# A change to a kernel

A Trainium2 kernel in raw Bass. Each change is traced through the code before it is run; then its result is given, and at the end why.

## The inputs

The reference program's inputs, by name, type and shape:

~~~text
x: float32 [32, 64, 1024]
itok_B_0_15: int32 [32]
L0_cond_weights: float32 [16, 64, 64]
L0_ffn_w_gate: float32 [8, 341, 128]
L0_ffn_w_up: float32 [8, 341, 128]
L0_ffn_w_down: float32 [8, 128, 341]
~~~

## The kernel

This version passes the check below. Parts that the changes do not touch are left out, as marked.

~~~python
from contextlib import ExitStack
import concourse.bass as bass
from concourse import mybir
ALU = mybir.AluOpType
ACT = mybir.ActivationFunctionType
F32 = mybir.dt.float32
F16 = mybir.dt.float16
BF16 = mybir.dt.bfloat16
I32 = mybir.dt.int32
AX = mybir.AxisListType
P = 128
TOK = 256
SUB = TOK // P
TRIPLES = [(1, 2, 3), (1, 4, 5), (1, 7, 6), (2, 4, 6), (2, 5, 7), (3, 4, 7), (3, 6, 5)]
GAM = (1, -1, 1, 1)
TAU = (-1, 1, -1, -1)
G2 = (-1, 1)
T2 = (-1, 1)
def octonion_signs():
    s = {(0, 0): 1}
    for i in range(1, 8):
        s[0, i] = 1
        s[i, 0] = 1
        s[i, i] = -1
    for a, b, c in TRIPLES:
        for x, y in ((a, b), (b, c), (c, a)):
            s[x, y] = 1
            s[y, x] = -1
    return [[s[i ^ k, i] for i in range(8)] for k in range(8)]
RHO = (1, 1, 1, 1, 1, 1, 1, -1)
KAPPA = (1, 1, 1, -1, 1, 1, 1, 1)
F_SIGN = {(0, 0): (1, 1, -1, 1), (0, 1): (1, -1, -1, -1), (1, 0): (-1, 1, 1, -1), (1, 1): (1, 1, -1, -1)}
def parity(n):
    return -1 if bin(n).count("1") % 2 else 1
def weight(*terms):
    return tuple(sorted(terms))
def plan():
    e = octonion_signs()
    part, q, pr, r = {}, {}, {}, {}
    for K in range(4):
        for p in range(4):
            a, b, c, d = e[K][p], e[K][p + 4], e[K + 4][p], e[K + 4][p + 4]
            A = K ^ p
            B = A + 4
            if GAM[K] * a * d == TAU[p]:
                part[K, p] = (A, a)
                r[0, K, p] = (weight((B, b), (A, -a * TAU[p])), p + 4)
                r[1, K, p] = (weight((B, c), (A, -a * GAM[K])), p)
            else:
                part[K, p] = (B, b * TAU[p])
                r[0, K, p] = (weight((A, a), (B, -b * TAU[p])), p)
                r[1, K, p] = (weight((A, d), (B, -b * GAM[K])), p + 4)
    for a in range(2):
        for b in range(2):
            X, Y = part[2 * a, 2 * b], part[2 * a, 2 * b + 1]
            Z, W = part[2 * a + 1, 2 * b], part[2 * a + 1, 2 * b + 1]
            if X[0] == W[0] and G2[a] * X[1] * W[1] == T2[b]:
                q[a, b] = weight(X)
                pr[2 * a, b] = (weight(Y, (X[0], -T2[b] * X[1])), 2 * b + 1)
                pr[2 * a + 1, b] = (weight(Z, (X[0], -G2[a] * X[1])), 2 * b)
            else:
                q[a, b] = weight((Y[0], T2[b] * Y[1]))
                pr[2 * a, b] = (weight(X, (Y[0], -T2[b] * Y[1])), 2 * b)
                pr[2 * a + 1, b] = (weight(W, (Y[0], -G2[a] * Y[1])), 2 * b + 1)
    for K in range(4):
        for h in range(2):
            total = {}
            def add(w, f, i):
                for j, s in w:
                    total[j, i] = total.get((j, i), 0) + s * f
            def add_s(w, f, p):
                add(w, f, p)
                add(w, f * TAU[p], p + 4)
            f = GAM[K] if h else 1
            g = G2[K // 2] if K % 2 else 1
            for b in range(2):
                add_s(q[K // 2, b], f * g, 2 * b)
# ... lines 78 to 99 left out
def build(nc, x, cond, cond_w, w_gate, w_up, w_down, out):
    NB, C, D = x.shape
    H8, D8 = w_gate.shape[1], w_gate.shape[2]
    NT = NB * C // TOK
    BPT = TOK // C
    assert D8 == P and D == 8 * P and 2 * C == P and w_down.shape == (8, P, H8)
    WIN = [0, P, H8 - P]
    DUP = 2 * P - WIN[2]
    NQ = len(WIN)
    CHUNKS = [(K, w) for w in range(NQ) for K in range(4)]
    NC = len(CHUNKS)
    NU = NC // 2
    NR = 2 * NQ
    NOP = 14
    TOP_Y = float(2 ** 14)
    TOP_H = float(2 ** 14)
    SQRT_SHIFT = float(2 ** 64)
    Y_AFTER = {1: 0, 2: 1, 4: 2, 5: 3}
    Y_AFTER_FIRST = {4: 0, 5: 1, 6: 2, 7: 3}
    NORM_AFTER, NORM_AFTER_FIRST = 7, 8
    TURN_AFTER = {1: 0, 2: 1, 3: 2}
    Z_LO_AFTER = {6: 0, 7: 1, 10: 2, 11: 3}
    CORR_AFTER = (4, 5, 6, 7)
    G_AFTER = 6
    Y_PIECES = [slice(0, 4), slice(4, 8), slice(8, 14)]
    NY = len(Y_PIECES)
# ... lines 126 to 132 left out
    NSLOT = len(slots)
    xr = x.rearrange("b c t -> (b c) t")
    outr = out.rearrange("b c t -> (b c) t")
    with ExitStack() as ctx:
        def sb(name, shape, dt):
            return ctx.enter_context(nc.sbuf_tensor(name, shape, dt))
        def sem(name):
            return ctx.enter_context(nc.semaphore(name))
# ... lines 141 to 145 left out
        y_sq = sb("y_sq", [P, 8, TOK], BF16)
        h_op = sb("h_op", [P, NC, 2, 2, TOK], F16)
        z_op = sb("z_op", [P, NR, 2, 4, TOK], F16)
        h_f = sb("h_f", [P, NC, 2, TOK], F32)
        h_pairs = sb("h_pairs", [P, 2, 2, TOK], F32)
        z_f = sb("z_f", [P, 4, TOK], F32)
        x_in = sb("x_in", [P, SUB, D], F32)
        o_sb = sb("o_sb", [P, SUB, D], F32)
        cond_bd = sb("cond_bd", [P, SUB, P], F32)
        q_sb = sb("q_sb", [P, 2, TOK], F32)
# ... lines 156 to 165 left out
        ps = ctx.enter_context(nc.psum_tensor("ps", [P, 8, 512], F32))
# ... lines 167 to 170 left out
        def by_window(ap):
            return ap.rearrange("p (w j d) -> p w j d", w=NQ, j=8)
        raw = [by_window(h_op_f32[:, 0:raw_n]), by_window(h_op_f32[:, raw_n:2 * raw_n])]
        raw_down = z_op_f16.bitcast(F32)[:, 0:8 * H8].rearrange("p (j d) -> p j d", j=8)
        turned_at = NR * 2 * 4 * TOK - 2 * raw_n
        assert turned_at >= 2 * 8 * H8
        gate_t = by_window(z_op_f16[:, turned_at:turned_at + raw_n])
# ... lines 178 to 181 left out
        tern = [by_window(h_f_flat[:, 0:raw_n // 2].bitcast(F16)),
                by_window(h_f_flat[:, raw_n // 2:raw_n].bitcast(F16))]
        tern_down = o_sb[:].rearrange("p a t -> p (a t)")[:, 0:4 * H8].bitcast(F16).rearrange(
            "p (j d) -> p j d", j=8)
        def col(n, w=1):
            return small[:, n:n + w]
# ... lines 188 to 192 left out
        def of_tile(T, n):
            return col(24 + 16 * (T % 2) + n)
        def y_norm2(T):
            return of_tile(T, 0)
        def y_pow(T):
            return of_tile(T, 1)
        def y_down(T):
            return of_tile(T, 2)
        def y_up(T):
            return of_tile(T, 3)
        def h_bound(T):
            return of_tile(T, 4)
        def h_pow(T):
            return of_tile(T, 5)
        def h_up(T):
            return of_tile(T, 6)
        def gate_scale(T):
            return of_tile(T, 7)
        def up_scale(T):
            return of_tile(T, 8)
        def down_scale(T):
            return of_tile(T, 9)
        Q_BANK, Y_BANK = 6, 7
        def bank_r(s, m):
            return ps[:, 3 * s + m, :].rearrange("p (h t) -> p h t", h=2)
        def bank_pr(s):
            return ps[:, 3 * s + 2, :].rearrange("p (m t) -> p m t", m=2)
        bank_q = ps[:, Q_BANK, :].rearrange("p (m t) -> p m t", m=2)
        def bank_y(T, r):
            n = [Y_BANK, 0, 1, 2][r] if T == 0 else Y_BANK
            return ps[:, n, :].rearrange("p (i t) -> p i t", i=2)
        bank_norm = ps[:, Y_BANK, 0:TOK]
        total = ps[:, Q_BANK, 0:1]
        def bank_t(n):
            return ps[:, n, :].bitcast(F16).rearrange("p (j d) -> p j d", j=8)
        def down_banks(s):
            return {"c0": ps[:, 3 * s, :].rearrange("p (k o) -> p k o", k=4),
                    "c1": ps[:, 3 * s + 1, :].rearrange("p (k o) -> p k o", k=4),
                    "u0": ps[:, 3 * s + 2, :].rearrange("p (r h o) -> p r h o", r=2, h=2),
                    "u1": ps[:, Q_BANK + s, :].rearrange("p (r h o) -> p r h o", r=2, h=2)}
        gate_loaded = [sem(f"gate_loaded_{w}") for w in range(NQ)]
        up_loaded = [sem(f"up_loaded_{w}") for w in range(NQ)]
# ... lines 235 to 237 left out
        x_loaded = sem("x_loaded")
        residual_loaded = [sem(f"residual_loaded_{s}") for s in range(SUB)]
        out_stored = [sem(f"out_stored_{s}") for s in range(SUB)]
        ones_set = sem("ones_set")
        ident_set = sem("ident_set")
# ... lines 243 to 264 left out
        y_ready = sem("y_ready")
        q_done = sem("q_done")
        q_copied = sem("q_copied")
        pr_done = sem("pr_done")
        gate_done = sem("gate_done")
        up_done = sem("up_done")
        p_ready = sem("p_ready")
        g_ready = sem("g_ready")
        u_ready = sem("u_ready")
        silu_ready = sem("silu_ready")
        h_ready = sem("h_ready")
        h_hi_ready = sem("h_hi_ready")
        h_copied = sem("h_copied")
        h_lo_ready = sem("h_lo_ready")
        pairs_ready = sem("pairs_ready")
        z_ready = sem("z_ready")
        pairs_ready_dve = sem("pairs_ready_dve")
        z_ready_dve = sem("z_ready_dve")
        z_hi_ready = sem("z_hi_ready")
        z_lo_ready = sem("z_lo_ready")
        down_c_done = sem("down_c_done")
        down_u_done = sem("down_u_done")
        ud_ready = sem("ud_ready")
        wd_ready = sem("wd_ready")
        c_added = sem("c_added")
        w_added = sem("w_added")
        o_ready = sem("o_ready")
        NS = 10
        z_dve = h_f[:, NC - 4:NC, 1, :]
        def z_of(k):
            return z_dve if k == NR - 1 else z_f[:]
        def pair_up(add, k, pairs):
            w, v = divmod(k, 2)
            for r0 in range(2):
                signs = [KAPPA[2 * a + 1 + 4 * v] * parity(r0) for a in range(2)]
                a_runs = [(slice(0, 2), signs[0])] if signs[0] == signs[1] else [
                    (slice(a, a + 1), signs[a]) for a in range(2)]
                for a, sign in a_runs:
                    c = 4 * w + 2 * a.start
                    n = a.stop - a.start
                    op = add(pairs[:, a, r0, :], h_f[:, c:c + 2 * n - 1:2, v, :],
                             h_f[:, c + 1:c + 2 * n:2, v, :], sign)
            return op
        g_blocks = []
        for (h, v), f in F_SIGN.items():
            for r in range(4):
                r1, r0 = divmod(r, 2)
                terms = [(4 * (h ^ v) + 2 * a + (r0 ^ (f[2 * a] != f[2 * a + 1])), f[2 * a] * (1, parity(r1))[a])
                         for a in range(2)]
                g_blocks.append((down_u[:, :, v, r, h, :], tuple(terms)))
        g_of_dve = [b for b in g_blocks if b[1][0][1] < 0 and b[1][1][1] < 0]
        g_of_pool = [b for b in g_blocks if b not in g_of_dve]
        def back_to_outputs(eng, s, r0):
            o = o_sb[:, s, :].rearrange("p (h a b o) -> p h a b o", h=2, a=2, b=2)
            for h in range(2):
                for k0 in range(2):
                    signs = [RHO[4 * h + 2 * k1 + k0] * parity(k0 & r0) for k1 in range(2)]
                    k1_runs = [(slice(0, 2), signs[0])] if signs[0] == signs[1] else [
                        (slice(k1, k1 + 1), signs[k1]) for k1 in range(2)]
                    for k1, sign in k1_runs:
                        dst = o[:, h, k1, k0, :]
                        last = eng.tensor_tensor(dst, dst, wd_sb[:, s, k1, r0, h, :],
                                                 ALU.add if sign > 0 else ALU.subtract)
            return last
        def back(eng, T, s):
            n = SUB * T + s
            eng.wait_ge(c_added, n + 1)
            eng.wait_ge(wd_ready, n + 1)
            back_to_outputs(eng, s, 0).then_inc(w_added, 1)
            eng.wait_ge(w_added, n + 1)
            back_to_outputs(eng, s, 1).then_inc(o_ready, 1)
        block = ctx.enter_context(nc.Block())
        @block.sync
        def _(sp):
            def load_x(T):
                if T > 0:
                    sp.wait_ge(y_done, 4 * T)
                sp.dma_start(x_in[:], xr[T * TOK:(T + 1) * TOK, :].rearrange("(s p) t -> p s t", p=P)
                             ).then_inc(x_loaded, 16)
            def load_cond(T):
                for b in range(BPT):
                    h = b % 2
                    which = sp.value_load(idx_sb[0:1, T * BPT + b:T * BPT + b + 1], min_val=0,
                                          max_val=cond_w.shape[0] - 1)
                    sp.dma_start(cond_bd[C * h:C * h + C, b // 2, C * h:C * h + C],
                                 cond_w[bass.ds(which, 1), :, :].rearrange("a c d -> (a c) d")
                                 ).then_inc(cond_loaded, 16)
            def rows(T, s):
                return slice(T * TOK + s * P, T * TOK + (s + 1) * P)
            def load_residual(T, s):
                if T > 0:
                    sp.wait_ge(out_stored[s], 16 * T)
                sp.dma_start(o_sb[:, s, :], xr[rows(T, s), :]).then_inc(residual_loaded[s], 16)
            def store(T, s):
                sp.wait_ge(o_ready, SUB * T + s + 1)
                sp.dma_start(outr[rows(T, s), :], o_sb[:, s, :]).then_inc(out_stored[s], 16)
            sp.dma_start(idx_sb[:], cond.rearrange("(a b) -> a b", a=1)).then_inc(idx_loaded, 16)
            for w in range(NQ):
                sp.dma_start(raw[0][:, w], w_gate[:, WIN[w]:WIN[w] + P, :].rearrange("j o d -> o j d")
                             ).then_inc(gate_loaded[w], 16)
            load_x(0)
            sp.wait_ge(idx_loaded, 16)
            sp.wait_ge(cond_zeroed, 1)
            load_cond(0)
            for w in range(NQ):
                sp.dma_start(raw[1][:, w], w_up[:, WIN[w]:WIN[w] + P, :].rearrange("j o d -> o j d")
                             ).then_inc(up_loaded[w], 16)
            sp.dma_start(raw_down, w_down.rearrange("j o d -> o j d")).then_inc(down_loaded, 16)
            load_x(1)
            load_cond(1)
            sp.wait_ge(transposed, 3 * NQ)
            for s in range(SUB):
                load_residual(0, s)
            for T in range(NT):
                if T + 2 < NT:
                    load_x(T + 2)
                    load_cond(T + 2)
                for s in range(SUB):
                    store(T, s)
                    if T + 1 < NT:
                        load_residual(T + 1, s)
            for s in range(SUB):
                sp.wait_ge(out_stored[s], 16 * NT)
        @block.gpsimd
        def _(pool):
            pool.memset(ones[:], 1.0).then_inc(ones_set, 1)
            pool.memset(ones_w2[:], 1.0).then_inc(ones_set, 1)
            pool.memset(ident[:], 0.0).then_inc(ones_set, 1)
            pool.memset(cond_bd[:], 0.0).then_inc(cond_zeroed, 1)
            pool.memset(ones_bf[:], 1.0).then_inc(ones_set, 1)
            pool.wait_ge(ones_set, 4)
            pool.memset(ones_w2[0:DUP, :], 0.0).then_inc(ones_set, 1)
            pool.affine_select(out=ident[:], in_=ident[:], compare_op=ALU.not_equal, fill=1.0, base=0,
                               pattern=[[-1, P]], channel_multiplier=1).then_inc(ident_set, 1)
            def signed_add(dst, a, b, sign):
                return pool.tensor_tensor(dst, a, b, ALU.add if sign > 0 else ALU.subtract)
            def sum_y(T):
                pool.wait_ge(y_copied, 4 * T + 4)
                if T > 0:
                    pool.wait_ge(y_ready, NY * T)
                for lo, hi in ((0, 1), (1, 2), (2, 4)):
                    signed_add(y_f[:, 8 + lo:8 + hi], y_f[:, lo:hi], y_f[:, 4 + lo:4 + hi], TAU[lo]
                               ).then_inc(y_summed, 1)
                pool.wait_ge(y_summed, 5 * T + 3)
                for b in range(2):
                    signed_add(y_f[:, 12 + b], y_f[:, 8 + 2 * b], y_f[:, 9 + 2 * b], T2[b]
                               ).then_inc(y_summed, 1)
            assert TAU[2] == TAU[3]
            def round_of_z(T, k):
                n = (NR - 1) * T + k
                pool.wait_ge(h_copied, NC * T + 4 * (k // 2) + 4)
                if n > 0:
                    pool.wait_ge(z_ready, n)
                pair_up(signed_add, k, h_pairs).then_inc(pairs_ready, 1)
                pool.wait_ge(pairs_ready, n + 1)
                if k > 0:
                    pool.wait_ge(z_lo_ready, NR * T + k)
                elif T > 0:
                    pool.wait_ge(z_lo_ready, NR * T)
                signed_add(z_f[:, 0:2], h_pairs[:, 0], h_pairs[:, 1], 1)
                signed_add(z_f[:, 2:4], h_pairs[:, 0], h_pairs[:, 1], -1).then_inc(z_ready, 1)
            def add_terms(dst, get, w):
                (ja, sa), (jb, sb_) = w
                return signed_add(dst, get(ja), get(jb), sb_) if sa > 0 else signed_add(dst, get(jb), get(ja), -1)
            def down_weights():
                pool.wait_ge(turned, 3 * NQ)
                pool.memset(down_t[0:DUP, NQ - 1], 0.0).then_inc(dup_zeroed, 1)
                pool.wait_ge(dup_zeroed, 1)
                pool.wait_ge(slots_built, 2 * NSLOT)
                for r0 in range(2):
                    signed_add(down_pairs[:, :, r0::2, :], down_t[:, :, 0::2, :], down_t[:, :, 1::2, :],
                               parity(r0)).then_inc(down_paired, 1)
                pool.wait_ge(down_paired, 2)
                for dst, w in g_of_pool:
                    add_terms(dst, lambda j: down_pairs[:, :, j, :], w).then_inc(down_g_ready, 1)
            sum_y(0)
            down_weights()
            for T in range(NT):
                if T > 0:
                    for s in range(SUB):
                        back(pool, T - 1, s)
                round_of_z(T, 0)
                round_of_z(T, 1)
                if T + 1 < NT:
                    sum_y(T + 1)
                for k in range(2, NR - 1):
                    round_of_z(T, k)
        @block.scalar
        def _(act):
            def copy_y(T, r):
                act.wait_ge(y_done, 4 * T + r + 1)
                if T > 0:
                    act.wait_ge(y_ready, NY * T)
                act.activation(y_f[:, 2 * r:2 * r + 2, :], bank_y(T, r), ACT.Copy).then_inc(y_copied, 1)
                if T > 0:
                    act.wait_ge(norm_done, T)
                act.activation(y_sq[:, 2 * r:2 * r + 2, :], bank_y(T, r), ACT.Square).then_inc(y_squared, 1)
            def y_hi(T):
                act.wait_ge(scales_set, NS * (T + 1))
                if T > 0:
                    act.wait_ge(pr_done, NC * T)
                    act.wait_ge(up_done, NC * T)
                for i, ops in enumerate(Y_PIECES):
                    if i == NY - 1:
                        act.wait_ge(y_summed, 5 * T + 5)
                    act.activation(y_op[:, ops, 0, :], y_f[:, ops], ACT.Copy, scale=y_up(T)
                                   ).then_inc(y_hi_ready, 1)
            def split_h(T, c):
                n, s = NC * T + c, c % 2
                act.wait_ge(h_ready, n + 1)
                if T > 0 and c == 0:
                    act.wait_ge(down_u_done, SUB * T)
                if T == 0 and c == 0:
                    act.wait_ge(tern_ready, 2)
                    act.wait_ge(transposed, 2 * NQ)
                act.activation(h_op[:, c, :, 0, :], bank_r(s, 0), ACT.Copy).then_inc(h_hi_ready, 1)
                if T > 0 and c % 4 == 0:
                    act.wait_ge(pairs_ready, (NR - 1) * (T - 1) + min(2 * (c // 4) + 2, NR - 1))
                    if c == NC - 4:
                        act.wait_ge(z_lo_ready, NR * T)
                act.activation(h_f[:, c], bank_r(s, 0), ACT.Copy).then_inc(h_copied, 1)
            def z_hi(T, k):
                if k == NR - 1:
                    act.wait_ge(z_ready_dve, T + 1)
                else:
                    act.wait_ge(z_ready, (NR - 1) * T + k + 1)
                if T == 0 and k == 0:
                    act.wait_ge(tern_ready, 2 + NQ)
# ... lines 493 to 498 left out
            def chunk(T, c):
                n, u, s = NC * T + c, NU * T + c // 2, c % 2
                if s == 0:
                    act.wait_ge(q_done, u + 1)
                    if n > 0:
                        act.wait_ge(p_ready, n)
                    act.activation(q_sb[:], bank_q, ACT.Copy).then_inc(q_copied, 1)
                if c > 0:
                    split_h(T, c - 1)
                act.wait_ge(g_ready, n + 1)
                act.activation(bank_r(s, 0), bank_r(s, 0), ACT.Silu, scale=gate_scale(T)).then_inc(silu_ready, 1)
            def copy_down(T, s):
                n = SUB * T + s
                act.wait_ge(down_u_done, n + 1)
                if T > 0:
                    act.wait_ge(wd_ready, n - 1)
                act.activation(ud_sb[:, s], down_banks(s)["u1"], ACT.Copy, scale=down_scale(T)).then_inc(ud_ready, 1)
            def turned_out(n, dst, w):
                act.wait_ge(transposed, n + 1)
                act.activation(dst, bank_t(w), ACT.Copy).then_inc(turned, 1)
            def sum_abs(n, src, size, dst):
                if n > 0:
                    act.wait_ge(abs_summed, n)
                act.activation(junk[:, 0:size], src, ACT.Abs, accum_out=dst).then_inc(abs_summed, 1)
            def sum_abs_of(m, w):
                act.wait_ge((gate_loaded, up_loaded)[m][w], 16)
                sum_abs(NQ * m + w, raw[m][:, w].rearrange("p j d -> p (j d)"), 8 * P, abs_sum[m][:, w:w + 1])
# ... lines 526 to 542 left out
            per_chunk = -(-len(corr_list) // len(CORR_AFTER))
            for T in range(NT):
                for c in range(NC):
                    chunk(T, c)
                    if T == 0 and c in TURN_AFTER:
# ... lines 548 to 551 left out
                    if T == 0 and c in CORR_AFTER:
                        act.wait_ge(dup_zeroed, 1)
                        i = per_chunk * CORR_AFTER.index(c)
                        for (h, v, p), (_, ((j, eight),)) in corr_list[i:i + per_chunk]:
                            act.activation(down_c[:, :, v, p, h, :], down_t[:, :, j, :], ACT.Copy,
                                           scale=float(eight)).then_inc(down_c_ready, 1)
                    if T + 1 < NT:
                        after = Y_AFTER if T > 0 else Y_AFTER_FIRST
                        if c in after:
                            copy_y(T + 1, after[c])
                    if c in Z_LO_AFTER:
                        z_hi(T, Z_LO_AFTER[c])
                split_h(T, NC - 1)
                if T + 1 < NT:
                    y_hi(T + 1)
                for k in range(len(Z_LO_AFTER), NR):
                    z_hi(T, k)
                for s in range(SUB):
                    copy_down(T, s)
        @block.vector
        def _(dve):
            count = 8 * H8 * P
            def signed_add(dst, a, b, sign):
                return dve.tensor_tensor(dst, a, b, ALU.add if sign > 0 else ALU.subtract)
            def scales(m):
                dve.wait_ge(total_ready, m + 1)
                for dst, f in ((scale[m], 1.0), (half[m], 0.5), (minus_half[m], -0.5)):
                    dve.tensor_scalar(dst, total, f / count, None, ALU.mult).then_inc(scale_ready, 1)
            def scales_of_ffn():
                dve.wait_ge(scale_ready, 6)
                dve.tensor_scalar(bound_scale, scale[0], scale[1], float(D), ALU.mult, ALU.mult).then_inc(
                    fixed_scales, 1)
                dve.tensor_scalar(up_top, scale[1], TOP_H, None, ALU.mult).then_inc(fixed_scales, 1)
            def scale_of_down():
                dve.wait_ge(scale_ready, 9)
                dve.tensor_scalar(down_top, scale[2], 0.25 / TOP_H, None, ALU.mult).then_inc(fixed_scales, 1)
            def ternary(m, dst, src, part=0):
                dve.wait_ge(scale_ready, 3 * (m + 1))
                dve.tensor_scalar(dst, src, minus_half[m], None, ALU.is_lt).then_inc(compared, 1)
                dve.wait_ge(compared, m + part + 1)
                dve.scalar_tensor_tensor(out=dst, in0=src, scalar=half[m], in1=dst, op0=ALU.is_gt,
                                         op1=ALU.subtract).then_inc(tern_ready, 1)
            def combine(dst, get, w):
                if len(w) == 1:
                    return dve.tensor_scalar(dst, get(w[0][0]), float(w[0][1]), None, ALU.mult)
                (ja, sa), (jb, sb_) = w
                if sa > 0:
                    return signed_add(dst, get(ja), get(jb), sb_)
                if sb_ > 0:
                    return signed_add(dst, get(jb), get(ja), -1)
                return dve.scalar_tensor_tensor(out=dst, in0=get(ja), scalar=-1.0, in1=get(jb), op0=ALU.mult,
                                                op1=ALU.subtract)
            def build_table(m):
                t = (gate_t, up_t)[m]
                dve.wait_ge(turned, NQ * (m + 1))
                for w, s in slots.items():
                    combine(table[m][:, s], lambda j: t[:, :, j, :], w).then_inc(slots_built, 1)
# ... lines 609 to 632 left out
            def y_lo(T):
                dve.wait_ge(scales_set, NS * (T + 1))
                for i, ops in enumerate(Y_PIECES):
                    dve.wait_ge(y_hi_ready, NY * T + i + 1)
                    dve.scalar_tensor_tensor(out=y_op[:, ops, 1, :], in0=y_f[:, ops], scalar=y_up(T),
                                             in1=y_op[:, ops, 0, :], op0=ALU.mult, op1=ALU.subtract
                                             ).then_inc(y_ready, 1)
            def h_lo(T, c):
                n, s = NC * T + c, c % 2
                dve.wait_ge(h_hi_ready, n + 1)
                dve.wait_ge(h_copied, n + 1)
                dve.tensor_tensor(h_op[:, c, :, 1, :], bank_r(s, 0), h_op[:, c, :, 0, :], ALU.subtract
                                  ).then_inc(h_lo_ready, 1)
            def z_lo(T, k):
                dve.wait_ge(z_hi_ready, NR * T + k + 1)
                dve.tensor_tensor(z_op[:, k, 1], z_of(k), z_op[:, k, 0], ALU.subtract).then_inc(z_lo_ready, 1)
            def last_round_of_z(T):
                dve.wait_ge(h_copied, NC * (T + 1))
                dve.wait_ge(h_ready, NC * (T + 1))
                pair_up(signed_add, NR - 1, pu_sb).then_inc(pairs_ready_dve, 1)
                dve.wait_ge(pairs_ready_dve, T + 1)
                signed_add(z_dve[:, 0:2], pu_sb[:, 0], pu_sb[:, 1], 1)
                signed_add(z_dve[:, 2:4], pu_sb[:, 0], pu_sb[:, 1], -1).then_inc(z_ready_dve, 1)
            def add_p(dst, bank, m, K):
                pm = p_sb[:, m:m + 1, :]
                if GAM[K] > 0:
                    return dve.tensor_tensor(dst, bank, pm.broadcast_to([P, 2, TOK]), ALU.add)
                signed_add(dst[:, 0], bank[:, 0], p_sb[:, m], 1)
                return signed_add(dst[:, 1], bank[:, 1], p_sb[:, m], -1)
            def chunk(T, c):
                n, u = NC * T + c, NU * T + c // 2
                K, s = CHUNKS[c][0], c % 2
                dve.wait_ge(q_copied, u + 1)
                dve.wait_ge(pr_done, n + 1)
                if n > 0:
                    dve.wait_ge(u_ready, n)
                if T > 0 and c == 0:
                    dve.wait_ge(z_ready_dve, T)
                signed_add(p_sb, bank_pr(s), q_sb[:], G2[K // 2] if K % 2 else 1).then_inc(p_ready, 1)
                if c > 0:
                    h_lo(T, c - 1)
                dve.wait_ge(p_ready, n + 1)
                dve.wait_ge(gate_done, n + 1)
                add_p(bank_r(s, 0), bank_r(s, 0), 0, K).then_inc(g_ready, 1)
                dve.wait_ge(up_done, n + 1)
                if n > 0:
                    dve.wait_ge(h_ready, n)
                add_p(u_sb[:], bank_r(s, 1), 1, K).then_inc(u_ready, 1)
                if c in Z_LO_AFTER:
                    pass
                dve.wait_ge(silu_ready, n + 1)
                dve.wait_ge(u_ready, n + 1)
                dve.scalar_tensor_tensor(out=bank_r(s, 0), in0=u_sb[:], scalar=up_scale(T), in1=bank_r(s, 0),
                                         op0=ALU.mult, op1=ALU.mult).then_inc(h_ready, 1)
            def add_down(T, s):
                n = SUB * T + s
                dve.wait_ge(residual_loaded[s], 16 * (T + 1))
                dve.wait_ge(down_c_done, n + 1)
                o = o_sb[:, s, :].rearrange("p (h k o) -> p h k o", h=2, k=4)
                for h in range(2):
                    last = dve.scalar_tensor_tensor(out=o[:, h], in0=down_banks(s)[f"c{h}"], scalar=down_scale(T),
                                                    in1=o[:, h], op0=ALU.mult, op1=ALU.add)
                last.then_inc(c_added, 1)
            def mix_down(T, s):
                n = SUB * T + s
                dve.wait_ge(down_u_done, n + 1)
                dve.wait_ge(ud_ready, n + 1)
                if T > 0:
                    dve.wait_ge(o_ready, n - 1)
                for k1 in range(2):
                    last = dve.scalar_tensor_tensor(out=wd_sb[:, s, k1], in0=down_banks(s)["u0"],
                                                    scalar=down_scale(T), in1=ud_sb[:, s], op0=ALU.mult,
                                                    op1=ALU.subtract if k1 else ALU.add)
                last.then_inc(wd_ready, 1)
            scales(0)
            ternary(0, tern[0], raw[0])
            build_table(0)
            scales(1)
            scales_of_ffn()
            scales(2)
            scale_of_down()
            ternary(1, tern[1], raw[1])
            dve.wait_ge(fixed_scales, 3)
            scales_of_tile(0)
            y_lo(0)
            build_table(1)
            for T in range(NT):
                for c in range(NC):
                    chunk(T, c)
                    if T == 0 and c < NQ:
                        part = slice(P * c, min(P * c + P, H8))
                        ternary(2, tern_down[:, :, part], raw_down[:, :, part], c)
                    if T == 0 and c == G_AFTER:
                        dve.wait_ge(down_paired, 2)
                        for dst, w in g_of_dve:
                            combine(dst, lambda j: down_pairs[:, :, j, :], w).then_inc(down_g_ready_dve, 1)
                    if c in Z_LO_AFTER:
                        z_lo(T, Z_LO_AFTER[c])
                    if T + 1 < NT and c == (NORM_AFTER if T > 0 else NORM_AFTER_FIRST) + 1:
                        scales_of_tile(T + 1)
                h_lo(T, NC - 1)
                last_round_of_z(T)
                for k in range(len(Z_LO_AFTER), NR):
                    z_lo(T, k)
                if T + 1 < NT:
                    y_lo(T + 1)
                for s in range(SUB):
                    add_down(T, s)
                for s in range(SUB):
                    mix_down(T, s)
            for s in range(SUB):
                back(dve, NT - 1, s)
        @block.tensor
        def _(pe):
            def sum_abs(m):
                pe.wait_ge(abs_summed, min(3 * m + 3, 7))
                if m < 2:
                    for w in range(NQ):
                        mm = pe.matmul(total, (ones_w2 if w == NQ - 1 else ones)[:], abs_sum[m][:, w:w + 1],
                                       start=(w == 0), stop=(w == NQ - 1))
                else:
                    mm = pe.matmul(total, ones[:], abs_sum[m], start=True, stop=True)
                mm.then_inc(total_ready, 1)
            def turn(m, w, bank):
                pe.wait_ge(tern_ready, m + 1 if m < 2 else 3 + w)
                for j in range(8):
                    src = tern[m][:, w, j, :] if m < 2 else tern_down[:, j, WIN[w]:WIN[w] + P]
                    mm = pe.transpose(bank_t(bank)[:, j, :], src, ident[:])
                mm.then_inc(transposed, 1)
            def y_round(T, r):
                if r == 0:
                    pe.wait_ge(x_loaded, 16 * (T + 1))
                    pe.wait_ge(cond_loaded, 16 * BPT * (T + 1))
                if T > 0:
                    pe.wait_ge(y_squared, 4 * T + r)
                    if r == 0:
                        pe.wait_ge(scales_set, NS * (T - 1) + 1)
                        if T > 1:
                            pe.wait_ge(ud_ready, SUB * (T - 1))
                for i in range(2):
                    for s in range(SUB):
                        f = P * (2 * r + i)
                        mm = pe.matmul(bank_y(T, r)[:, i, P * s:P * s + P], x_in[:, s, f:f + P], cond_bd[:, s, :],
                                       start=True, stop=True)
                mm.then_inc(y_done, 1)
            def row_norms(T):
                pe.wait_ge(y_squared, 4 * T + 4)
                for i in range(8):
                    mm = pe.matmul(bank_norm, ones_bf[:], y_sq[:, i, :], start=(i == 0), stop=(i == 7))
                mm.then_inc(norm_done, 1)
            def group(dst, m, terms):
                for i, (slot, q, op) in enumerate(terms):
                    for e in range(2):
                        mm = pe.matmul(dst, table[m][:, slot, q, :], y_op[:, op, e, :],
                                       start=(i == 0 and e == 0), stop=(i == len(terms) - 1 and e == 1))
                return mm
            def shared_pair(T, c):
                K, q = CHUNKS[c]
                u = NU * T + c // 2
                if u > 0:
                    pe.wait_ge(q_copied, u)
                if T > 0 and c == 0:
                    pe.wait_ge(ud_ready, SUB * (T - 1) + 1)
                for m in range(2):
                    mm = group(bank_q[:, m], m, [(slots[wq[K // 2, b]], q, 12 + b) for b in range(2)])
                mm.then_inc(q_done, 1)
            def shared(T, c):
                K, q = CHUNKS[c]
                n, s = NC * T + c, c % 2
                if n >= 2:
                    pe.wait_ge(p_ready, n - 1)
                if T > 0 and c < 2:
                    pe.wait_ge(wd_ready, SUB * (T - 1) + c + 1)
                for m in range(2):
                    mm = group(bank_pr(s)[:, m], m, [(slots[wpr[K, b][0]], q, 8 + wpr[K, b][1]) for b in range(2)])
                mm.then_inc(pr_done, 1)
            def own(T, c):
                K, q = CHUNKS[c]
                n, s = NC * T + c, c % 2
                if T > 0 and c < 2:
                    pe.wait_ge(c_added, SUB * (T - 1) + c + 1)
                for m in range(2):
                    if n >= 2:
                        if m == 0:
                            pe.wait_ge(h_lo_ready, n - 1)
                            pe.wait_ge(h_copied, n - 1)
                        else:
                            pe.wait_ge(u_ready, n - 1)
                    if T == 0 and c == 0 and m == 1:
                        pe.wait_ge(slots_built, 2 * NSLOT)
                    for h in range(2):
                        mm = group(bank_r(s, m)[:, h], m, [(slots[wr[h, K, p][0]], q, wr[h, K, p][1])
                                                           for p in range(4)])
                    mm.then_inc(up_done if m else gate_done, 1)
            def gate_up(T, c):
                if c == 0:
                    pe.wait_ge(y_ready, NY * T + 2)
                    own(T, c)
                    pe.wait_ge(y_ready, NY * T + 3)
                    shared_pair(T, c)
                    shared(T, c)
                else:
                    if c % 2 == 0:
                        shared_pair(T, c)
                    shared(T, c)
                    own(T, c)
            def down_c_of(w):
                for p in range(4):
                    for v in range(2):
                        for e in range(2):
                            for h in range(2):
                                yield (f"c{h}", corr[h, v, p][0], h_op[:, 4 * w + p, v, e], down_c[:, w, v, p, h])
            def down_u_of(w):
                for v in range(2):
                    for e in range(2):
                        for r in range(4):
                            yield f"u{r // 2}", r % 2, z_op[:, 2 * w + v, e, r], down_u[:, w, v, r]
            def down_part(s, products, first, last):
                banks = down_banks(s)
                products = list(products)
                begun = set() if first else {"c0", "c1", "u0", "u1"}
                ends = {bank: i for i, (bank, *_) in enumerate(products)}
                for i, (bank, place, operand, weights) in enumerate(products):
                    mm = pe.matmul(banks[bank][:, place], operand[:, P * s:P * s + P], weights,
                                   start=(bank not in begun), stop=(last and i == ends[bank]), skip_group_check=True)
                    begun.add(bank)
                return mm
            def down(T):
                n = SUB * T
                done = NC * (T + 1)
                if T == 0:
                    pe.wait_ge(down_c_ready, len(corr))
                    pe.wait_ge(down_g_ready, len(g_of_pool))
                    pe.wait_ge(down_g_ready_dve, len(g_of_dve))
                for s in range(SUB):
                    pe.wait_ge(h_lo_ready, done - 1 + s)
                    pe.wait_ge(h_copied, done - 1 + s)
                    pe.wait_ge(u_ready, done - 1 + s)
                    pe.wait_ge(p_ready, done - 1 + s)
                    if s == 0:
                        pe.wait_ge(q_copied, NU * (T + 1))
                    elif T + 1 < NT:
                        pe.wait_ge(scales_set, NS * (T + 1) + 1)
                    for w in range(2):
                        down_part(s, down_c_of(w), w == 0, False)
                        pe.wait_ge(z_lo_ready, NR * T + 2 * w + 2)
                        down_part(s, down_u_of(w), w == 0, False)
                pe.wait_ge(h_lo_ready, done)
                for s in range(SUB):
                    down_part(s, down_c_of(2), False, True).then_inc(down_c_done, 1)
                pe.wait_ge(z_lo_ready, NR * (T + 1))
                for s in range(SUB):
                    down_part(s, down_u_of(2), False, True).then_inc(down_u_done, 1)
            pe.wait_ge(ones_set, 5)
            pe.wait_ge(ident_set, 1)
            sum_abs(0)
            for r in range(3):
                y_round(0, r)
            for w in range(NQ):
                turn(0, w, 3 + w)
            y_round(0, 3)
            pe.wait_ge(y_copied, 1)
            row_norms(0)
            pe.wait_ge(scale_ready, 3)
            sum_abs(1)
            pe.wait_ge(scale_ready, 6)
            sum_abs(2)
            pe.wait_ge(turned, NQ)
            for w in range(NQ):
                turn(1, w, w)
            pe.wait_ge(turned, 2 * NQ)
            pe.wait_ge(slots_built, NSLOT)
            pe.wait_ge(scale_ready, 9)
            for T in range(NT):
                for c in range(NC):
                    gate_up(T, c)
                    if T == 0 and c in TURN_AFTER:
                        w = TURN_AFTER[c]
                        pe.wait_ge(scales_set, 1)
                        pe.wait_ge(turned, 2 * NQ + w)
                        turn(2, w, Y_BANK)
                    if T + 1 < NT:
                        after = Y_AFTER if T > 0 else Y_AFTER_FIRST
                        if c in after:
                            if T == 0 and after[c] == 0:
                                pe.wait_ge(turned, 3 * NQ)
                            y_round(T + 1, after[c])
                        if c == (NORM_AFTER if T > 0 else NORM_AFTER_FIRST):
                            row_norms(T + 1)
                down(T)
_INS = ["x", "itok_B_0_15", "L0_cond_weights", "L0_ffn_w_gate", "L0_ffn_w_up", "L0_ffn_w_down"]
def kernel(**inputs):
    import numpy as _np
    import concourse.bacc as _bacc
    from concourse import mybir as _mybir
    from concourse.bass_utils import run_bass_kernel_spmd as _run
    nc = _bacc.Bacc("TRN2", target_bir_lowering=False, num_devices=1)
    arrays, args = {}, []
    for name in _INS:
        a = _np.ascontiguousarray(inputs[name])
        arrays[f"in_{name}_dram"] = a
        args.append(nc.dram_tensor(f"in_{name}_dram", a.shape, _mybir.dt.from_np(a.dtype), kind="ExternalInput").ap())
    args.append(nc.dram_tensor("out_dram", inputs["x"].shape, F32, kind="ExternalOutput").ap())
    build(nc, *args)
    r = _run(nc, [arrays], core_ids=[0])
    return r.results[0]["out_dram"]
~~~

## The check

Each version is built for the chip and then run in the instruction-level simulator with its race detector on. The run must end, and the outputs must be finite and agree with the reference within bounds. A version can fail by a data race, a semaphore race, a deadlock, NaN or inf, wrong values, a read of memory that it has not written, or a refusal by the build. The simulator fills memory that was never written with NaN and refuses most reads of bytes that still belong to an earlier tile.

## Change 1, to the kernel above

~~~diff
--- before.py
+++ after.py
@@ -288,6 +288,7 @@
         wd_ready = sem("wd_ready")
         c_added = sem("c_added")
         w_added = sem("w_added")
+        o_mixed = sem("o_mixed")
         o_ready = sem("o_ready")
         NS = 10
         z_dve = h_f[:, NC - 4:NC, 1, :]
@@ -379,12 +380,17 @@
                 if T + 2 < NT:
                     load_x(T + 2)
                     load_cond(T + 2)
-                for s in range(SUB):
-                    store(T, s)
-                    if T + 1 < NT:
+                if T + 1 < NT:
+                    for s in range(SUB):
+                        store(T, s)
                         load_residual(T + 1, s)
+            store(NT - 1, 0)
+            for h in range(2):
+                cols = slice(h * D // 2, (h + 1) * D // 2)
+                sp.wait_ge(c_added, SUB * NT + h)
+                sp.dma_start(outr[rows(NT - 1, 1), cols], o_sb[:, 1, cols]).then_inc(out_stored[1], 16)
             for s in range(SUB):
-                sp.wait_ge(out_stored[s], 16 * NT)
+                sp.wait_ge(out_stored[s], 16 * (NT + s))
         @block.gpsimd
         def _(pool):
             pool.memset(ones[:], 1.0).then_inc(ones_set, 1)
@@ -449,6 +455,7 @@
                     sum_y(T + 1)
                 for k in range(2, NR - 1):
                     round_of_z(T, k)
+            back(pool, NT - 1, 0)
         @block.scalar
         def _(act):
             def copy_y(T, r):
@@ -684,12 +691,12 @@
                 dve.wait_ge(u_ready, n + 1)
                 dve.scalar_tensor_tensor(out=bank_r(s, 0), in0=u_sb[:], scalar=up_scale(T), in1=bank_r(s, 0),
                                          op0=ALU.mult, op1=ALU.mult).then_inc(h_ready, 1)
-            def add_down(T, s):
+            def add_down(T, s, halves=(0, 1)):
                 n = SUB * T + s
                 dve.wait_ge(residual_loaded[s], 16 * (T + 1))
-                dve.wait_ge(down_c_done, n + 1)
+                dve.wait_ge(down_c_done, n + 1 + (halves[0] if T == NT - 1 else 0))
                 o = o_sb[:, s, :].rearrange("p (h k o) -> p h k o", h=2, k=4)
-                for h in range(2):
+                for h in halves:
                     last = dve.scalar_tensor_tensor(out=o[:, h], in0=down_banks(s)[f"c{h}"], scalar=down_scale(T),
                                                     in1=o[:, h], op0=ALU.mult, op1=ALU.add)
                 last.then_inc(c_added, 1)
@@ -736,12 +743,23 @@
                     z_lo(T, k)
                 if T + 1 < NT:
                     y_lo(T + 1)
-                for s in range(SUB):
-                    add_down(T, s)
-                for s in range(SUB):
-                    mix_down(T, s)
-            for s in range(SUB):
-                back(dve, NT - 1, s)
+                if T + 1 < NT:
+                    for s in range(SUB):
+                        add_down(T, s)
+                    for s in range(SUB):
+                        mix_down(T, s)
+            T = NT - 1
+            add_down(T, 0)
+            mix_down(T, 0)
+            mix_down(T, 1)
+            dve.wait_ge(residual_loaded[1], 16 * NT)
+            dve.wait_ge(wd_ready, SUB * NT)
+            back_to_outputs(dve, 1, 0).then_inc(o_mixed, 1)
+            dve.wait_ge(o_mixed, 1)
+            back_to_outputs(dve, 1, 1).then_inc(o_mixed, 1)
+            dve.wait_ge(o_mixed, 2)
+            for h in range(2):
+                add_down(T, 1, (h,))
         @block.tensor
         def _(pe):
             def sum_abs(m):
@@ -836,27 +854,52 @@
                         shared_pair(T, c)
                     shared(T, c)
                     own(T, c)
-            def down_c_of(w):
+            def down_c_of(w, halves=(0, 1)):
                 for p in range(4):
                     for v in range(2):
                         for e in range(2):
-                            for h in range(2):
+                            for h in halves:
                                 yield (f"c{h}", corr[h, v, p][0], h_op[:, 4 * w + p, v, e], down_c[:, w, v, p, h])
             def down_u_of(w):
                 for v in range(2):
                     for e in range(2):
                         for r in range(4):
                             yield f"u{r // 2}", r % 2, z_op[:, 2 * w + v, e, r], down_u[:, w, v, r]
-            def down_part(s, products, first, last):
+            def down_part(s, products, first, last, names=("c0", "c1", "u0", "u1")):
                 banks = down_banks(s)
                 products = list(products)
-                begun = set() if first else {"c0", "c1", "u0", "u1"}
+                begun = set() if first else set(names)
                 ends = {bank: i for i, (bank, *_) in enumerate(products)}
                 for i, (bank, place, operand, weights) in enumerate(products):
                     mm = pe.matmul(banks[bank][:, place], operand[:, P * s:P * s + P], weights,
                                    start=(bank not in begun), stop=(last and i == ends[bank]), skip_group_check=True)
                     begun.add(bank)
                 return mm
+            def down_banks_free(T, s):
+                done = NC * (T + 1)
+                pe.wait_ge(h_lo_ready, done - 1 + s)
+                pe.wait_ge(h_copied, done - 1 + s)
+                pe.wait_ge(u_ready, done - 1 + s)
+                pe.wait_ge(p_ready, done - 1 + s)
+            def last_down(T):
+                n = NR * T
+                down_banks_free(T, 0)
+                pe.wait_ge(q_copied, NU * (T + 1))
+                for w in range(2):
+                    down_part(0, down_c_of(w), w == 0, False)
+                    pe.wait_ge(z_lo_ready, n + 2 * w + 2)
+                    down_part(0, down_u_of(w), w == 0, False)
+                down_banks_free(T, 1)
+                for w in range(2):
+                    down_part(1, down_u_of(w), w == 0, False, ("u0", "u1"))
+                down_part(0, down_c_of(2), False, True).then_inc(down_c_done, 1)
+                pe.wait_ge(z_lo_ready, n + NR)
+                down_part(0, down_u_of(2), False, True).then_inc(down_u_done, 1)
+                down_part(1, down_u_of(2), False, True).then_inc(down_u_done, 1)
+                for h in range(2):
+                    for w in range(NQ):
+                        mm = down_part(1, down_c_of(w, (h,)), w == 0, w == NQ - 1, (f"c{h}",))
+                    mm.then_inc(down_c_done, 1)
             def down(T):
                 n = SUB * T
                 done = NC * (T + 1)
@@ -865,13 +908,10 @@
                     pe.wait_ge(down_g_ready, len(g_of_pool))
                     pe.wait_ge(down_g_ready_dve, len(g_of_dve))
                 for s in range(SUB):
-                    pe.wait_ge(h_lo_ready, done - 1 + s)
-                    pe.wait_ge(h_copied, done - 1 + s)
-                    pe.wait_ge(u_ready, done - 1 + s)
-                    pe.wait_ge(p_ready, done - 1 + s)
+                    down_banks_free(T, s)
                     if s == 0:
                         pe.wait_ge(q_copied, NU * (T + 1))
-                    elif T + 1 < NT:
+                    else:
                         pe.wait_ge(scales_set, NS * (T + 1) + 1)
                     for w in range(2):
                         down_part(s, down_c_of(w), w == 0, False)
@@ -919,7 +959,10 @@
                             y_round(T + 1, after[c])
                         if c == (NORM_AFTER if T > 0 else NORM_AFTER_FIRST):
                             row_norms(T + 1)
-                down(T)
+                if T + 1 < NT:
+                    down(T)
+                else:
+                    last_down(T)
 _INS = ["x", "itok_B_0_15", "L0_cond_weights", "L0_ffn_w_gate", "L0_ffn_w_up", "L0_ffn_w_down"]
 def kernel(**inputs):
     import numpy as _np
~~~

### Trace

1. The hunks, in order.
 - A semaphore `o_mixed` is added.
 - SP: tiles 0..NT-2 store and reload as before. The last tile stores slot 0 by `store(NT - 1, 0)` and slot 1 as two column halves gated on `c_added`. The final wait becomes `16 * (NT + s)`.
 - Pool: `back(pool, NT - 1, 0)` is appended, touching `o_sb[:, 0]`, `wd_sb[:, 0]`, `w_added`, `o_ready`.
 - DVE `add_down` gains `halves` and a `down_c_done` threshold that depends on them.
 - DVE tail: `add_down(T, 0)`, both `mix_down`, `back_to_outputs` for slot 1 with `o_mixed`, then two half `add_down`.
 - PE: `down_c_of` gains `halves`, `down_part` gains `names`; `down_banks_free` and `last_down` are new; `down` loses its last-tile case; the caller picks between them.

2. Sizes. WIN has three entries, so NQ = 3, NC = 12, NU = 6, NR = 6, SUB = 2. `load_x(1)` is unconditional, so NT is at least 2. Let L = NT-1. Then `down(0)` always runs and its waits on `down_c_ready`, `down_g_ready` and `down_g_ready_dve` still precede `last_down` on PE. In `down`, turning `elif T + 1 < NT` into `else` changes nothing, since `down` is now called only for T+1 < NT.

3. PSUM banks in `last_down`. Slot 0 owns c0=0, c1=1, u0=2, u1=6; slot 1 owns 3, 4, 5, 7. Are they free when first written? `down_banks_free(T, 0)` waits for done-1 on `h_lo_ready`, `h_copied`, `u_ready`, `p_ready`, which covers chunk 10, the last even chunk, hence banks 0, 1, 2. `q_copied, NU * (T + 1)` covers bank 6. `down_banks_free(T, 1)` asks for done, covering chunk 11 and banks 3, 4, 5, before the first slot-1 matmul.

4. Bank 7 has no explicit wait in `last_down`. Who used it last? `y_round(L, ...)` and `row_norms(L)` write it during tile L-1; ACT reads it in `copy_y` and the Square, and `row_norms` waits `y_squared, 4 * T + 4`. The norm reader `scales_of_tile` is left out, but `y_hi(L)` and `y_lo(L)` wait `scales_set, NS * (T + 1)`, and PE waits `y_ready` in `gate_up(L, 0)`. Also, `down(L-1)` waits `scales_set, NS * (T + 1) + 1` before taking bank 7 itself. After that, u1 of slot 1 for tile L-1 is read by `copy_down(L-1, 1)`. Is that read ordered before the new write? DVE's `mix_down(L-1, 1)` waits `ud_ready` and raises `wd_ready`, and `shared(L, 1)` on PE waits `wd_ready, SUB * (T - 1) + c + 1` = 2L. Ordered.

5. Accumulation flags. For slot 1 the u banks begin with `w == 0` and `begun` empty, so the first matmul into u0 and into u1 each carries start. The Trainium skill says that flag clears the written-bits of the whole bank, and later matmuls overwrite where a bit is clear; the second place in each bank therefore begins by overwriting. w=1 passes `("u0", "u1")`, w=2 the default names, so no restart. For c, h=0 runs w=0,1,2 into bank 3: one start at w=0, names `("c0",)` afterwards. h=1 repeats this in bank 4. The set of products per bank equals the old set, merely grouped by h.

6. Operands in `last_down`. Slot 0, w=0 and 1, reads `h_op` chunks 0..7, covered by done-1, and z rounds 0..3 by `n + 2 * w + 2`. Slot 1's u with w=0, 1 follows that wait of n+4. Slot 0's c with w=2 reads chunks 8..11 after `h_lo_ready` reached done. The u parts with w=2 follow `n + NR`. Slot 1's c comes after everything. No operand is early.

7. `down_c_done` values: 2L on entry; slot 0 gives 2L+1, slot 1 h=0 gives 2L+2, h=1 gives 2L+3. `add_down(L, 0)` has n=2L, halves[0]=0, wait 2L+1. `add_down(L, 1, (0,))`: n=2L+1, wait 2L+2. `(1,)`: wait 2L+3. Each matches its bank. While DVE reads bank 3, PE writes bank 4, a different bank. `down_u_done` rises 2L+1 then 2L+2, matching `copy_down` and `mix_down`; those reads touch 2, 6, 5, 7 after PE is finished with each.

8. Could the DVE order hang? DVE blocks on `down_c_done` 2L+1, then `down_u_done` 2L+1 and 2L+2 with `ud_ready`. PE in `last_down` needs only `h_lo_ready` and kin, `q_copied` and `z_lo_ready`, all raised before the DVE tail (z_lo for k=4, 5 precede it). ACT's `copy_down` needs `wd_ready` n-1: 2L-1 for slot 0 and 2L for slot 1, both reached at tile L-1. `mix_down` waits `o_ready` 2L-1 and 2L, raised by pool's `back(pool, L-1, s)` at the start of tile L. Nothing waits in a circle.

9. Pool's `back(pool, L, 0)`: n=2L, waits `c_added` 2L+1 and `wd_ready` 2L+1, both from slot 0 of the tail. `w_added` stands at 2L from pool's earlier calls, so its wait for 2L+1 is met only by its own increment. `o_ready` becomes 2L+1, which `store(NT - 1, 0)` wants. Could `mix_down(L, 1)` or DVE's `back_to_outputs` clash with it? They touch `wd_sb[:, 1]` and `o_sb[:, 1]`, pool touches index 0. All operands are SBUF, legal for pool.

10. DVE slot 1: `residual_loaded[1]` 16*NT comes from `load_residual(NT-1, 1)` issued in the loop trip T=NT-2. `wd_ready` 2NT covers both k1 writes. The r0=0 pass updates disjoint outputs; `o_mixed` 1 separates r0=1, and `o_mixed` 2 separates `add_down`. Dropping the `c_added` wait here is consistent: the c sum now comes after the mix, and only float rounding order changes.

11. SP. `c_added` is 2L before the tail, 2L+1 after slot 0, 2NT after slot 1 h=0, 2NT+1 after h=1. The waits `SUB * NT + h` are 2NT and 2NT+1. Half 0 is columns 0..511, the same as `o[:, 0]` in `(h k o)`; DVE meanwhile writes 512..1023. No overlap.

12. Does sharing `out_stored[1]` between two DMAs in flight make a race? The Trainium skill warns that an intermediate value does not tell which transfer has landed. The count before is 16L, the two add 32, total 16(NT+1); the only remaining wait is `16 * (NT + 1)`, the full sum. Slot 0 ends at 16*NT. The `load_residual` waits ask at most 16L and precede both half stores. No partial wait exists.

13. Build questions: one extra semaphore stays below the 256 on the core, of which some are reserved, as printed; no buffer grows; `T = NT - 1` in DVE's body is shadowed by parameters in the helpers. `down_plan`, `plan`, `scales_of_tile` and `z_hi` are partly unseen, but their calls do not move.

14. Weighing. No fault was followed to an end. The riskiest new access is the slot-1 half store overlapping the second `add_down`, closed by `sp.wait_ge(c_added, SUB * NT + h)` and disjoint columns; next comes the reuse of bank 7, closed in step 4. The forecast is a pass.

Verdict before the run: it passes the check (chance of passing: 90 in 100).

### Result

The version passed the check. It also gave the right result on a Trainium2 chip.

## Why change 1 passed

A near version failed with a semaphore race:

~~~text
SemaphoreRace: Pool (I-1244) waits for semaphore $163 w_added >= 15, which can be met by Pool (I-1242) (incremented it to 15) and also by DVE (I-4489) (incremented it to 16): on hardware the wait may pass after either.
~~~

From that version to this one:

~~~diff
--- before.py
+++ after.py
@@ -755,8 +755,8 @@
             dve.wait_ge(residual_loaded[1], 16 * NT)
             dve.wait_ge(wd_ready, SUB * NT)
-            back_to_outputs(dve, 1, 0).then_inc(w_added, 1)
-            dve.wait_ge(w_added, SUB * NT)
+            back_to_outputs(dve, 1, 0).then_inc(o_mixed, 1)
+            dve.wait_ge(o_mixed, 1)
             back_to_outputs(dve, 1, 1).then_inc(o_mixed, 1)
-            dve.wait_ge(o_mixed, 1)
+            dve.wait_ge(o_mixed, 2)
             for h in range(2):
                 add_down(T, 1, (h,))
~~~

The most fragile place is the last tile's tail, where Pool and DVE mix `o_sb` slots 0 and 1 at the same time. `back(pool, NT - 1, 0)` raises `w_added` and then waits for `n + 1`. DVE does the same two-pass work on slot 1, but counts its own passes on `o_mixed`: `back_to_outputs(dve, 1, 0).then_inc(o_mixed, 1)` and `dve.wait_ge(o_mixed, 1)`. Pool is therefore the only engine that raises `w_added`.

The near version put DVE's first pass on `w_added`. The message's counts, 15 and 16, match n = 14 and `SUB * NT` = 16, hence NT = 8. Pool's wait for 15 was meant for its own increment. DVE's tail waits on `down_c_done`, `down_u_done`, `ud_ready`, `residual_loaded`, `wd_ready` and `o_ready` up to 14, none of which comes after that Pool wait, so DVE's increment could arrive first and meet it. Pool's second pass could then start before its first had finished. The deciding rule fits the message: an increment that a wait does not count, but that can also meet it, must be ordered after that wait or after the increments that it counts.

In the kernel before the change both engines used `w_added`, but DVE came later. `mix_down` for the last tile waits `o_ready` up to 14, which Pool raises only after its `w_added` waits.

The store halves hold by `sp.wait_ge(c_added, SUB * NT + h)` and disjoint columns.

The trace in hindsight. The forecast was right. Step 9 decided it: it found that "its wait for 2L+1 is met only by its own increment", exactly what the near version broke. Step 10 supplied the other half, that `o_mixed` 1 and 2 order DVE's passes. Step 13's semaphore total rests on declarations partly left out; the successful build settles it. Step 4 rests partly on unseen lines for bank 7: `y_hi` and `y_lo` print their `scales_set` waits, but the lines that read the norm and raise `scales_set` are left out. The pass leaves no race reported for that bank, and the chip run gave the right result.

To carry over. When work that one engine did at the end is split between two engines running at once, check every counter that either part raises and waits on: if both raise it and nothing orders one's increment after the other's wait or after the increments which that wait counts, give one part its own semaphore.
